# A change to a kernel

A Trainium2 kernel in raw Bass. Each change is traced through the code before it is run; then its result is given, and at the end why.

## The inputs

The reference program's inputs, by name, type and shape:

~~~text
L0_attn_x: float32 [16, 256, 128]
L0_attn_w_in: float32 [384, 128]
L0_attn_w_out: float32 [128, 128]
L0_ffn_gate_w: float32 [8, 128]
L0_ffn_wg: float32 [8, 128, 176]
L0_ffn_wu: float32 [8, 128, 176]
L0_ffn_wd: float32 [8, 176, 128]
L0_ffn_swg: float32 [128, 352]
L0_ffn_swu: float32 [128, 352]
L0_ffn_swd: float32 [352, 128]
L1_attn_Wq: float32 [128, 128]
L1_attn_bq: float32 [128]
L1_attn_Wk: float32 [128, 128]
L1_attn_bk: float32 [128]
L1_attn_Wv: float32 [128, 128]
L1_attn_bv: float32 [128]
L1_attn_Wo: float32 [128, 128]
L1_attn_bo: float32 [128]
L1_attn_rel_bias: float32 [16, 257]
L1_ffn_wqkv: float32 [2, 128, 1536]
L1_ffn_q_scale: float32 [2, 64]
L1_ffn_k_scale: float32 [2, 64]
L1_ffn_wo: float32 [2, 512, 128]
L1_ffn_ln_g: float32 [2, 128]
L1_ffn_ln_b: float32 [2, 128]
L1_ffn_w1: float32 [2, 128, 682]
L1_ffn_b1: float32 [2, 682]
L1_ffn_w2: float32 [2, 341, 128]
L1_ffn_b2: float32 [2, 128]
~~~

## The kernel

This version passes the check below. Parts that the changes do not touch are left out, as marked.

~~~python
import numpy as np
import concourse.bass as bass
from concourse import mybir
from contextlib import ExitStack
F32 = mybir.dt.float32
F32R = mybir.dt.float32r
BF16 = mybir.dt.bfloat16
I32 = mybir.dt.int32
ALU = mybir.AluOpType
ACT = mybir.ActivationFunctionType
AX = mybir.AxisListType
P = 128
NBATCH, SEQ = 16, 256
TPB = SEQ // P
NT = NBATCH * TPB
H, D = 16, 8
WIN = 64
NE, INTER, SHARED = 8, 176, 352
ROUTED = NE * INTER
FEAT = ROUTED + SHARED
FH, FD = 8, 64
INNER = FH * FD
HID = 341
# ... lines 24 to 29 left out
def window_masks():
# ... lines 31 to 34 left out
    first = valid & ((np.arange(P)[:, None] >= WIN) | (k >= WIN))
    return np.stack([first, valid], 1), delta
def shape_constants():
# ... lines 38 to 41 left out
    bias = slopes[None, :, None] * delta[:, None, :].astype(np.float32)
    l0_table = np.where(valid[:, :, None, :], bias[:, None], MASKED).astype(np.float32)
    half = np.arange(0, FD, 2, dtype=np.float32)
# ... lines 45 to 48 left out
    power = (t - SEQ // 2) / np.float32(WIN // 2)
    scale = base[None, :] ** power[:, None]
    scale = np.concatenate([scale, scale], -1).astype(np.float32)
    sign = np.where(np.arange(FD) < FD // 2, -1.0, 1.0).astype(np.float32)
    cos, sin = np.cos(freqs), np.sin(freqs) * sign
    rot = np.stack([cos * scale * 8.0, sin * scale * 8.0, cos / scale, sin / scale], 1)
    rotary = rot.reshape(TPB, P, 4, FD).transpose(1, 0, 2, 3).astype(np.float32)
    select = np.zeros((NE, ROUTED), np.float32)
    select[np.arange(ROUTED) // INTER, np.arange(ROUTED)] = 1.0
    below = (np.arange(NE)[None, :] < np.arange(NE)[:, None]).astype(np.float32)
    return {
        "c_ident": np.eye(P, dtype=np.float32),
        "c_flip": np.eye(P, dtype=np.float32)[::-1].copy(),
        "c_l0_table": l0_table,
# ... lines 63 to 69 stand in the diff
    ctx = ExitStack()
    with ctx:
        X = ctx.enter_context(nc.sbuf_tensor("X", [P, NT, P], F32))
        Y = ctx.enter_context(nc.sbuf_tensor("Y", [P, NT, P], F32))
        S = ctx.enter_context(nc.sbuf_tensor("S", [P, NT, P], F32))
        ident = ctx.enter_context(nc.sbuf_tensor("ident", [P, P], F32))
        wparts = ctx.enter_context(nc.sbuf_tensor("wparts", [P, NT, 3 * NE], F32))
        wgu = ctx.enter_context(nc.sbuf_tensor("wgu", [P, 2, FEAT], F32))
# ... lines 78 to 80 left out
        ps = ctx.enter_context(nc.psum_tensor("ps", [P, 8, 512], F32))
        skew = nc.dram_tensor("skew_scratch", (H, 512), F32, kind="Internal").ap()
        load_inputs(nc, t, X, ident, wgu, wd, sel, experts_loaded)
# ... lines 84 to 91 left out
def load_inputs(nc, t, X, ident, wgu, wd, sel, experts_loaded):
    NR, full = ROUTED // P, SHARED // P
    with nc.semaphore("x_loaded") as x_loaded, nc.Block() as block:
        @block.sync
        def _(sp):
            xv = t["L0_attn_x"].rearrange("b (t p) e -> p (b t) e", p=P)
            for q in range(4):
                sp.dma_start(X[:, 8 * q:8 * q + 8, :], xv[:, 8 * q:8 * q + 8, :]).then_inc(x_loaded, 16)
            sp.dma_start(ident[:, :], t["c_ident"]).then_inc(x_loaded, 16)
# ... lines 101 to 111 left out
def rsqrt(nc, dve, r, v, tmp):
    nc.vector.tensor_scalar(r.bitcast(I32), v.bitcast(I32), -0.5, RSQRT_MAGIC, ALU.mult, ALU.add)
    dve.drain()
    for _ in range(3):
        nc.vector.scalar_tensor_tensor(tmp, v, -0.5, r, ALU.mult, ALU.mult)
        dve.drain()
        nc.vector.tensor_tensor(tmp, tmp, r, ALU.mult)
        dve.drain()
        nc.vector.scalar_tensor_tensor(r, tmp, 1.5, r, ALU.add, ALU.mult)
        dve.drain()
# ... lines 122 to 133 left out
def layernorm(nc, name, X, Y):
    with ExitStack() as c:
# ... lines 136 to 141 left out
        def _(dve):
# ... lines 143 to 151 left out
def router(nc, t, ps, ident, Y, wparts):
    with ExitStack() as c:
# ... lines 154 to 156 left out
        xs = c.enter_context(nc.sbuf_tensor("r_xs", [P, 4, P], F32))
        xT = c.enter_context(nc.sbuf_tensor("r_xT", [P, 512], F32))
        lg = c.enter_context(nc.sbuf_tensor("r_lg", [P, NT, NE], F32))
# ... lines 160 to 165 left out
        sem = lambda n: c.enter_context(nc.semaphore("r_" + n))
        loaded, gate_T, gate_sb, staged, x_T, x_sb, logits, lg_sb, shifted, exped = map(sem, (
# ... lines 168 to 172 left out
        def _(sp):
# ... lines 174 to 178 left out
        def _(pool):
# ... lines 180 to 183 left out
        def _(pe):
# ... lines 185 to 200 left out
        def _(act):
            act.wait_ge(gate_T, 1)
            nc.scalar.activation(gwT[:, :], ps[:, 0, 0:NE], ACT.Copy).then_inc(gate_sb, 1)
            with act.Fori(0, ROUNDS) as i:
                act.wait_ge(x_T, i + 1 + START)
                act.wait_ge(logits, i + START)
                nc.scalar.activation(xT[:, :], ps[:, 1, :], ACT.Copy).then_inc(x_sb, 1)
            act.wait_ge(shifted, 1)
            nc.scalar.activation(lg[:], lg[:], ACT.Exp).then_inc(exped, 1)
        @block.vector
        def _(dve):
# ... lines 212 to 215 left out
            dve.drain()
            bc = lambda a: a[:, :].unsqueeze(2).broadcast_to([P, NT, NE])
            nc.vector.tensor_reduce(st[:, :], lg[:], AX.X, ALU.max)
            dve.drain()
            nc.vector.tensor_tensor(lg[:], lg[:], bc(st), ALU.subtract).then_inc(shifted, 1)
            dve.wait_ge(exped, 1)
            nc.vector.tensor_reduce(st[:, :], lg[:], AX.X, ALU.add)
            dve.drain()
            nc.vector.reciprocal(st[:, :], st[:, :])
            dve.drain()
            nc.vector.tensor_tensor(lg[:], lg[:], bc(st), ALU.mult)
            dve.drain()
            other = lg[:].unsqueeze(2).broadcast_to([P, NT, NE, NE])
            own = lg[:].unsqueeze(3).broadcast_to([P, NT, NE, NE])
# ... lines 230 to 232 left out
            dve.drain()
            dve.wait_ge(loaded, 32)
            nc.vector.tensor_tensor(eq[:], eq[:], lower, ALU.mult)
            dve.drain()
            nc.vector.tensor_tensor(gt[:], gt[:], eq[:], ALU.add)
            dve.drain()
            nc.vector.tensor_reduce(rank[:], gt[:], AX.X, ALU.add)
            dve.drain()
            nc.vector.tensor_scalar(rank[:], rank[:], 1.5, None, ALU.is_lt)
            dve.drain()
            nc.vector.tensor_tensor(wdense[:], lg[:], rank[:], ALU.mult)
            dve.drain()
            nc.vector.tensor_reduce(st[:, :], wdense[:], AX.X, ALU.add)
            dve.drain()
            nc.vector.tensor_scalar(st[:, :], st[:, :], 1e-20, None, ALU.add)
            dve.drain()
            nc.vector.reciprocal(st[:, :], st[:, :])
            dve.drain()
            nc.vector.tensor_tensor(wdense[:], wdense[:], bc(st), ALU.mult)
            dve.drain()
            for v in range(3):
                part = wparts[:, :, NE * v:NE * (v + 1)]
                nc.vector.tensor_copy(rounded[:], wdense[:])
                dve.drain()
                nc.vector.tensor_copy(part, rounded[:])
                dve.drain()
                if v < 2:
                    nc.vector.tensor_tensor(wdense[:], wdense[:], part, ALU.subtract)
                    dve.drain()
# ... lines 262 to 367 stand in the diff
                                 allow_slow_non_contiguous=True).then_inc(b_loaded, 16)
                for j, b in enumerate(("bv", "bo")):
                    sp.dma_start(bvo[:, j, :], t["L1_attn_" + b].unsqueeze(0).broadcast_to([P, P])).then_inc(b_loaded, 16)
                sp.wait_ge(rel_ext, 3)
                sp.dma_start(skew, ext[:, :]).then_inc(rel_out, 16)
                sp.wait_ge(rel_out, 16)
                for tile in range(TPB):
# ... lines 375 to 411 stand in the diff
            for j in range(4):
                last = nc.tensor.transpose(ps[:, 0, j * P:(j + 1) * P], wnat[:, j, :], ident[:, :])
            last.then_inc(wT_ps, 1)
# ... lines 415 to 421 stand in the diff
                    for b in range(8):
                        last = nc.tensor.matmul(ps[:, b, :], flip[:, :], rows[:, b * 512:(b + 1) * 512], start=True, stop=True)
# ... lines 424 to 529 stand in the diff
            act.wait_ge(wT_ps, 1)
            act.wait_ge(zeroed, NZERO)
            nc.scalar.activation(wT[:], ps[:, 0, :].rearrange("p (c e) -> p c e", c=4), ACT.Copy).then_inc(wT_sb, 1)
            if not windowed:
                act.wait_ge(b_loaded, NBL)
# ... lines 535 to 577 stand in the diff
                dve.wait_ge(rel_loaded, 16)
                nc.vector.tensor_copy(ext[:, 127:384], rel[:, ::-1]).then_inc(rel_ext, 1)
                nc.vector.tensor_copy(ext[:, 0:127], rel[:, 256:257].broadcast_to([H, 127])).then_inc(rel_ext, 1)
                nc.vector.tensor_copy(ext[:, 384:512], rel[:, 0:1].broadcast_to([H, 128])).then_inc(rel_ext, 1)
# ... lines 582 to 660 stand in the diff
    N = 512
    ROUNDS = NBATCH * SEQ // N
    wgu, wd, sel, loaded = weights
    HBUF = 3
    with ExitStack() as c:
        sb = lambda n, s, d=F32: c.enter_context(nc.sbuf_tensor("e_" + n, s, d))
        sem = lambda n: c.enter_context(nc.semaphore("e_" + n))
        wgu_hi, wgu_lo = sb("wgu_hi", [P, 2, FEAT], F32R), sb("wgu_lo", [P, 2, FEAT], F32R)
        wd_hi, wd_lo = sb("wd_hi", [P, NC, P], F32R), sb("wd_lo", [P, NC, P], F32R)
        sel16 = sb("sel16", [3 * NE, ROUTED], BF16)
        xs = sb("xs", [P, 4, P])
        ws = sb("ws", [P, 4, 3 * NE])
        xT = sb("xT", [P, 2, 2, N], F32R)
        wT = sb("wT", [3 * NE, 2, N], BF16)
# ... lines 675 to 679 left out
        (w_hi, w_lo, sel_sb, staged, x_T, x_hi, x_lo, w_T, w_sb, gate_ps, up_ps, route_ps, gate_sb, h1, h2, h_hi,
         h_lo, down, out_sb, out_T, x_new) = map(sem, (
# ... lines 682 to 692 left out
        def exists(i):
            return not isinstance(i, int) or 0 <= i < ROUNDS
        def after(eng, signal, count):
            if not isinstance(count, int) or count > 0:
                eng.wait_ge(signal, count)
        @block.sync
        def _(sp):
            def stage(i):
                sp.dma_start(xs[:], Y[:, bass.ds(i * 4, 4), :]).then_inc(staged, 16)
                sp.dma_start(ws[:], wparts[:, bass.ds(i * 4, 4), :]).then_inc(staged, 16)
# ... lines 703 to 707 left out
            sp.wait_ge(staged, 32 * ROUNDS)
        @block.tensor
        def _(pe):
# ... lines 711 to 766 left out
        def _(act):
# ... lines 768 to 808 left out
        def _(pool):
            def part(i, parity):
                if exists(i):
                    for b in range(NC):
                        n = CH[b][1]
                        pool.wait_ge(h_hi, i * NC + b + 1)
                        nc.gpsimd.tensor_tensor(hh[0:n, b % HBUF, 1, :], h[0:n, b % HBUF, :],
                                                hh[0:n, b % HBUF, 0, :].bitcast(F32), ALU.subtract).then_inc(h_lo, 1)
            rounds(pool, part)
        @block.vector
        def _(dve):
# ... lines 820 to 857 left out
def inner_layers(nc, t, ps, ident, Y):
    KW = 2 * WIN
    N = 512
    MLP_ROUNDS = NBATCH * SEQ // N
    TILES = NBATCH * TPB
    CH = chunks(HID)
    NC = len(CH)
    with ExitStack() as c:
        sb = lambda n, s: c.enter_context(nc.sbuf_tensor("i_" + n, s, F32))
        sem = lambda n: c.enter_context(nc.semaphore("i_" + n))
# ... lines 868 to 879 left out
        qk = sb("qk", [P, TPB, 2, FH, FD])
# ... lines 881 to 885 left out
        qT = sb("qT", [P, 4, P])
        kT = sb("kT", [P, 4, WIN + SEQ])
        V = sb("V", [P, 2, 2, TPB, INNER])
        prob = sb("prob", [P, TPB, FH, KW])
        nmax = sb("nmax", [P, TPB, FH])
        den = sb("den", [P, TPB, FH])
        probT = sb("probT", [P, 1024])
        oT = sb("oT", [P, 4, P])
# ... lines 894 to 916 left out
        NZERO = 4
        def sequences(eng, part):
            part(-1, 1)
            part(0, 0)
            with eng.Fori(0, (NBATCH - 4) // 2) as r:
                part(r * 2 + 1, 1)
                part(r * 2 + 2, 0)
            for i in range(NBATCH - 3, NBATCH + 1):
                part(i, i % 2)
        def tile_at(i, k, ahead):
            return i + (k + ahead) // TPB, (k + ahead) % TPB
        def exists(i):
            return not isinstance(i, int) or 0 <= i < NBATCH
# ... lines 930 to 938 left out
        def _(sp):
# ... lines 940 to 944 left out
            with sp.Fori(0, DEPTH) as l:
# ... lines 946 to 954 left out
                for j in range(2):
                    at = j * HID
# ... lines 957 to 978 left out
        def _(pool):
# ... lines 980 to 983 left out
            with pool.Fori(0, DEPTH) as l:
# ... lines 985 to 993 left out
                def normalise(i, k):
                    pool.wait_ge(inverted, (l * NBATCH + i) * TPB + k + 1)
                    nc.gpsimd.tensor_tensor(prob[:, k], prob[:, k],
                                            den[:, k].unsqueeze(2).broadcast_to([P, FH, KW]),
                                            ALU.mult).then_inc(normed, 1)
                def part(i, parity):
                    for k in range(TPB):
                        if exists(i + 1):
                            rotate(i + 1, k)
                        if exists(i):
                            normalise(i, k)
# ... lines 1005 to 1045 left out
                def score(i, k):
                    for h in range(FH):
                        r, u = FD * (h % 2), h // 2
                        keys = kT[r:r + FD, u].rearrange("p (b w) -> p b w", w=WIN)
                        for a in range(2):
                            if a:
                                window = keys[:, 2 * k + 1:2 * k + 3]
                            else:
                                window = keys[:, 2 * k + 1:(2 * k - 1 if k else None):-1]
                            last = nc.tensor.matmul(ps[WIN * a:WIN * (a + 1), 2 + h % 2, u * KW:(u + 1) * KW],
                                                    qT[r:r + FD, u, WIN * a:WIN * (a + 1)], window, start=True, stop=True)
                    last.then_inc(scores, 1)
# ... lines 1058 to 1065 left out
                def sums(i, k, parity):
                    m = count(i, k)
                    pe.wait_ge(zeroed, NZERO)
                    pe.wait_ge(v_sb, m + 1 + CREDIT)
                    pe.wait_ge(o_sb, m + CREDIT)
                    pe.wait_ge(pT_sb, m + 1 + CREDIT)
                    for h in range(FH):
                        slot = h % 2 * 4 + h // 2
                        for a in range(2):
                            last = nc.tensor.matmul(ps[FD * (h % 2):FD * (h % 2 + 1), 6, h // 2 * P + WIN * a:h // 2 * P + WIN * (a + 1)],
                                                    V[:, parity, 1 - a, k, FD * h:FD * (h + 1)],
                                                    probT[:, slot * P + WIN * a:slot * P + WIN * (a + 1)],
                                                    start=True, stop=True)
                    last.then_inc(pv_done, 1)
# ... lines 1080 to 1180 left out
                def exp(i, k):
                    act.wait_ge(max_done, count(i, k) + 1)
                    for h in range(FH):
                        last = nc.scalar.activation(prob[:, k, h, :], prob[:, k, h, :], ACT.Exp,
                                                    bias=nmax[:, k, h:h + 1], accum_out=den[:, k, h:h + 1])
                    last.then_inc(exped, 1)
                def keep_probT(i, k):
                    act.wait_ge(p_T, count(i, k) + 1 + CREDIT)
                    nc.scalar.activation(probT[:, :].rearrange("p (b q) -> p b q", b=2), ps[:, 4:6, :],
                                         ACT.Copy).then_inc(pT_sb, 1)
# ... lines 1191 to 1193 left out
                def part(i, parity):
                    for k in range(TPB):
                        last, ahead = tile_at(i, k, -1), tile_at(i, k, 1)
                        if exists(i + 1):
                            keep_qk(i + 1, k)
                        if exists(last[0]):
                            keep_probT(*last)
                        if exists(i):
                            exp(i, k)
                        if exists(last[0]):
                            keep_sums(*last)
                        if exists(i + 1):
                            keep_v(i + 1, k, 1 - parity)
                        if exists(ahead[0]):
                            keep_qkT(*ahead)
# ... lines 1209 to 1280 left out
                def invert(i, k):
                    dve.wait_ge(exped, count(i, k) + 1)
                    nc.vector.reciprocal(den[:, k], den[:, k]).then_inc(inverted, 1)
# ... lines 1284 to 1338 left out
        sem = lambda n: c.enter_context(nc.semaphore("f_" + n))
# ... lines 1340 to 1385 left out
~~~

## The check

Each version is built for the chip and then run in the instruction-level simulator with its race detector on. The run must end, and the outputs must be finite and agree with the reference within bounds. A version can fail by a data race, a semaphore race, a deadlock, NaN or inf, wrong values, a read of memory that it has not written, or a refusal by the build. The simulator fills memory that was never written with NaN and refuses most reads of bytes that still belong to an earlier tile. The race detector takes semaphore waits and drains, with what follows from them, as order. Queue order serves between TensorE's matmuls and transposes, except in the row-tile case below; on another engine it does not order a compute instruction's write after an earlier compute instruction's read, whatever the distance. It also counts as data races, when nothing orders them, two engines on one PSUM bank and 32-partition quadrant, reads included; two matmuls from different row tiles of one tiling mode into one bank and quadrant; and two Pool instructions in which different Q7 cores both read or both write the same 16 partitions, the cores being counted from each operand's start partition. A wait on an engine's compute instruction covers its earlier compute instructions. Most reads of SBUF or PSUM bytes last written under another tensor's name are refused, padding included.

## Change 1, to the kernel above

~~~diff
--- before.py
+++ after.py
@@ -63,7 +63,7 @@
         "c_ffn_mask": ffn_mask,
         "c_rotary": rotary,
         "c_select": np.tile(select, (3, 1)),
-        "c_heads": np.repeat(np.eye(H, dtype=np.float32), D, 0),
+        "c_quad": np.tile(np.repeat(np.eye(4, dtype=np.float32), D, 0), (4, 1)),
         "c_below": np.broadcast_to(below.reshape(1, NE * NE), (P, NE * NE)).copy(),
     }
 def build_kernel(nc, t, out):
@@ -262,106 +262,83 @@
 def head_attention(nc, name, windowed, t, ps, ident, Y, S, skew):
     KW = 2 * WIN if windowed else SEQ
     HG = 1024 // KW
-    GPT = H // HG
-    G = TPB * GPT
+    NU = H // HG
+    U = TPB * NU
+    UNITS = NBATCH * U
+    TILES = NBATCH * TPB
     PAD = WIN if windowed else 0
-    NBUF = 4
     SCALE = float(1.0 / np.sqrt(np.float32(D)))
     NVT = 2 if windowed else 1
-    HB = 512 // KW
+    KT = 1 if windowed else TPB
+    AHEAD, NBUF = 4, 5
     QG = 4
-    NQ = H // QG
+    XX = HG // 2
     with ExitStack() as c:
         sb = lambda n, s: c.enter_context(nc.sbuf_tensor(name + "_" + n, s, F32))
         sem = lambda n: c.enter_context(nc.semaphore(name + "_" + n))
         wnat = sb("wnat", [P, 4, P])
         wT = sb("wT", [P, 4, P])
-        heads = sb("heads", [P, H])
+        own = sb("own", [P, QG])
         table = sb("table", [P, TPB, H, KW])
-        xs = sb("xs", [P, TPB, P])
-        xT = sb("xT", [P, PAD + SEQ])
+        xT = sb("xT", [P, 2, PAD + SEQ])
         qT = sb("qT", [P, 2, SEQ])
         kT = sb("kT", [P, SEQ])
-        kM = sb("kM", [P, 2, H, PAD + SEQ])
-        V = sb("V", [P, 2, NVT, TPB, NQ, QG, 40])
+        kM = sb("kM", [P, 2, QG, PAD + SEQ])
+        V = sb("V", [P, 2, NVT, TPB, 4, QG, 40])
+        ones = sb("ones", [P, QG, 40])
         prob = sb("prob", [P, NBUF, HG, KW])
-        nmax = sb("nmax", [P, NBUF, HG])
-        den = sb("den", [P, NBUF, HG])
-        probT = sb("probT", [P, 2, 1024])
-        oT = sb("oT", [P, P])
+        top = sb("top", [P, NBUF, HG])
+        probT = sb("probT", [P, 4, 1024])
+        rden = sb("rden", [P, P])
+        oT = sb("oT", [P, 2, P])
         bvo = sb("bvo", [P, 2, P])
         if not windowed:
-            bqk = sb("bqk", [P, 2])
+            bqk = sb("bqk", [P, 3])
             rel = sb("rel", [H, 257])
             ext = sb("ext", [H, 512])
             flip = sb("flip", [P, P])
             rel_loaded, rel_ext, rel_out, rel_in, flipped, turned, bq_scaled = map(sem, (
                 "rel_loaded", "rel_ext", "rel_out", "rel_in", "flipped", "turned", "bq_scaled"))
-        (w_loaded, b_loaded, zeroed, wT_ps, wT_sb, staged, aux_ps, aux_free, masked, scores, biased, max_done,
-         exped, inverted, normed, p_T, pT_sb, pv_done, o_sb) = map(sem, (
-            "w_loaded", "b_loaded", "zeroed", "wT_ps", "wT_sb", "staged", "aux_ps", "aux_free", "masked", "scores",
-            "biased", "max_done", "exped", "inverted", "normed", "p_T", "pT_sb", "pv_done", "o_sb"))
+        (w_loaded, b_loaded, zeroed, wT_ps, wT_sb, aux_ps, aux_free, k_sb, masked, scores, biased, max_done,
+         shifted, exped, p_T, pT_sb, pv, o_sb) = map(sem, (
+            "w_loaded", "b_loaded", "zeroed", "wT_ps", "wT_sb", "aux_ps", "aux_free", "k_sb", "masked", "scores",
+            "biased", "max_done", "shifted", "exped", "p_T", "pT_sb", "pv", "o_sb"))
         block = c.enter_context(nc.Block())
         NWL = 64 if not windowed else 32
-        if windowed:
-            AHEAD = 2
-            FRONT = [(0, "A", "x"), (0, "B", "qk"), (1, "C", "v")]
-            MASKS = {1: (0, 1), 2: (2, 3)}
-        else:
-            AHEAD = 3
-            FRONT = [(0, "B", "x"), (1, "B", "qk"), (3, "B", "v")]
-            MASKS = {2: (0,), 3: (1,), 4: (2,), 5: (3,)}
-        JOBS = [(g, s, kind, -1, 0) for g, s, kind in FRONT]
-        for tile in range(TPB):
-            at = (tile + 1) * GPT - 1 + 2
-            JOBS.append((at % G, "C", "y", at // G, tile))
-        JOBS.sort(key=lambda j: (j[0], j[1], j[2]))
-        def has(i, job):
-            return not isinstance(i, int) or 0 <= i - job[3] < NBATCH
-        def jobs_before(i):
-            if isinstance(i, int):
-                return len(FRONT) + sum(has(j, job) for j in range(i) for job in JOBS)
-            return i * len(JOBS) + (jobs_before(1) - len(JOBS))
-        def jobs_at(i, g, slots):
-            count = 0
-            for job in JOBS:
-                if has(i, job):
-                    if job[0] == g and job[1] in slots:
-                        yield jobs_before(i) + count, job[2], i - job[3], job[4]
-                    count += 1
-        def job_of(i, kind):
-            if isinstance(i, int) and i == 0:
-                return [job[2] for job in FRONT].index(kind) + 1
-            return jobs_before(i - 1) + [job[2] for job in JOBS if has(i - 1, job)].index(kind) + 1
-        def sequences(eng, part):
-            part(0, 0)
-            with eng.Fori(0, (NBATCH - 2) // 2) as r:
-                part(r * 2 + 1, 1)
-                part(r * 2 + 2, 0)
-            part(NBATCH - 1, 1)
-            part(NBATCH, 0)
+        NBL = 32 if windowed else 16 * 6
+        NZERO = 5 + (2 if windowed else 0)
+        AT = {"x": -7, "qk": -6, "v": 0} if windowed else {"x": -8, "qk": -7, "v": -3}
+        FIRST = AT["x"]
+        LAST = UNITS + 4
+        JOBS = sorted([(i * U + AT[kind], 0, kind, i, 0) for i in range(NBATCH) for kind in AT]
+                      + [((T + 1) * NU + 3, 1, "y", T // TPB, T % TPB) for T in range(TILES)])
+        def jobs_at(step, place):
+            return [(n, kind, i, tile) for n, (s, p, kind, i, tile) in enumerate(JOBS) if (s, p) == (step, place)]
+        def job_of(kind, i, tile=0):
+            return [j[2:] for j in JOBS].index((kind, i, tile)) + 1
+        def unit(n):
+            T, u = n // NU, n % NU
+            half, pair = u % 2, u // 2
+            return T // TPB, T % TPB, pair, half
+        def head(n, b, xx):
+            _, _, pair, half = unit(n)
+            return QG * (2 * half + b) + XX * pair + xx
         def after(eng, signal, count):
-            if not isinstance(count, int) or count > 0:
+            if count > 0:
                 eng.wait_ge(signal, count)
-        def group_at(i, g, ahead):
-            at = g + ahead
-            return i + at // G, at % G, i * G + at
-        def exists(i):
-            return not isinstance(i, int) or 0 <= i < NBATCH
-        NBL = 32 if windowed else 16 * 6
         @block.sync
         def _(sp):
             if windowed:
                 wi = t["L0_attn_w_in"].rearrange("(c p) e -> p c e", p=P)
                 sp.dma_start(wnat[:, 0:3, :], wi).then_inc(w_loaded, 16)
                 sp.dma_start(wnat[:, 3, :], t["L0_attn_w_out"]).then_inc(w_loaded, 16)
-                sp.dma_start(heads[:, :], t["c_heads"]).then_inc(b_loaded, 16)
+                sp.dma_start(own[:, :], t["c_quad"]).then_inc(b_loaded, 16)
                 sp.dma_start(table[:], t["c_l0_table"]).then_inc(b_loaded, 16)
             else:
                 sp.dma_start(rel[:, :], t["L1_attn_rel_bias"]).then_inc(rel_loaded, 16)
                 for j, w in enumerate(("Wq", "Wk", "Wv", "Wo")):
                     sp.dma_start(wnat[:, j, :], t["L1_attn_" + w]).then_inc(w_loaded, 16)
-                sp.dma_start(heads[:, :], t["c_heads"]).then_inc(b_loaded, 16)
+                sp.dma_start(own[:, :], t["c_quad"]).then_inc(b_loaded, 16)
                 sp.dma_start(flip[:, :], t["c_flip"]).then_inc(b_loaded, 16)
                 for j, b in enumerate(("bq", "bk")):
                     sp.dma_start(bqk[:, j:j + 1], t["L1_attn_" + b].unsqueeze(1),
@@ -375,37 +352,38 @@
                     after(sp, flipped, tile)
                     src = bass.AP(tensor=skew.tensor, offset=skew.offset + P - P * tile,
                                   ap=[[1, P], [512, H], [1, SEQ]])
-                    sp.dma_start(prob[:].rearrange("p n a k -> p (n a) k"), src).then_inc(rel_in, 16)
-            def stage(i):
-                sp.dma_start(xs[:], Y[:, bass.ds(i * TPB, TPB), :]).then_inc(staged, 16)
-            stage(0)
-            for i in range(1, 3):
-                sp.wait_ge(aux_ps, job_of(i - 1, "x"))
-                stage(i)
-            with sp.Fori(3, NBATCH) as i:
-                sp.wait_ge(aux_ps, job_of(i - 1, "x"))
-                stage(i)
-            sp.wait_ge(staged, 16 * NBATCH)
-        NZERO = 3 if windowed else 1
+                    sp.dma_start(prob[:, 0:4].rearrange("p n a k -> p (n a) k"), src).then_inc(rel_in, 16)
+                sp.wait_ge(rel_in, 16 * TPB)
+            sp.wait_ge(w_loaded, NWL)
+            sp.wait_ge(b_loaded, NBL)
         @block.gpsimd
         def _(pool):
             nc.gpsimd.memset(V[:], 0.0).then_inc(zeroed, 1)
+            nc.gpsimd.memset(ones[:], 0.0)
+            pool.drain()
+            for x in range(QG):
+                nc.gpsimd.memset(ones[:, x, 0:D], 1.0).then_inc(zeroed, 1)
             if windowed:
-                nc.gpsimd.memset(xT[:, 0:PAD], 0.0).then_inc(zeroed, 1)
+                nc.gpsimd.memset(xT[:, :, 0:PAD], 0.0).then_inc(zeroed, 1)
                 nc.gpsimd.memset(kM[:, :, :, 0:PAD], 0.0).then_inc(zeroed, 1)
-            def normalise(n, slot):
-                pool.wait_ge(inverted, n + 1)
+            pool.wait_ge(b_loaded, NBL)
+            pool.wait_ge(zeroed, NZERO)
+            def mask_keys(i):
+                pool.wait_ge(k_sb, i + 1)
+                nc.gpsimd.tensor_tensor(kM[:, i % 2, :, PAD:PAD + SEQ], kT[:, :].unsqueeze(1).broadcast_to([P, QG, SEQ]),
+                                        own[:, :].unsqueeze(2).broadcast_to([P, QG, SEQ]), ALU.mult).then_inc(masked, 1)
+            def shift(n):
+                slot = n % NBUF
+                pool.wait_ge(max_done, n + 1)
                 s = prob[:, slot]
-                nc.gpsimd.tensor_tensor(s, s, den[:, slot].unsqueeze(2).broadcast_to([P, HG, KW]),
-                                        ALU.mult).then_inc(normed, 1)
-            def part(i, parity):
-                for g in range(G):
-                    seq, gg, n = group_at(i, g, AHEAD - 1)
-                    if exists(seq):
-                        normalise(n, gg % NBUF)
-            for g in range(AHEAD - 1):
-                normalise(g, g)
-            sequences(pool, part)
+                nc.gpsimd.tensor_tensor(s, s, top[:, slot].unsqueeze(2).broadcast_to([P, HG, KW]),
+                                        ALU.subtract).then_inc(shifted, 1)
+            mask_keys(0)
+            for n in range(UNITS):
+                i, r = divmod(n + (3 if windowed else 4), U)
+                if r == 0 and 1 <= i < NBATCH:
+                    mask_keys(i)
+                shift(n)
         @block.tensor
         def _(pe):
             pe.wait_ge(w_loaded, NWL)
@@ -415,7 +393,7 @@
             pe.wait_ge(wT_sb, 1)
             if not windowed:
                 pe.wait_ge(b_loaded, NBL)
-                rows = prob[:].rearrange("p n a k -> p (n a k)")
+                rows = prob[:, 0:4].rearrange("p n a k -> p (n a k)")
                 for tile in range(TPB):
                     pe.wait_ge(rel_in, 16 * (tile + 1))
                     after(pe, turned, tile)
@@ -424,106 +402,99 @@
                     last.then_inc(flipped, 1)
                 pe.wait_ge(turned, TPB)
             pe.wait_ge(zeroed, NZERO)
-            def job(before, kind, i, parity, tile):
-                after(pe, aux_free, before)
+            def job(n, kind, i, tile):
+                after(pe, aux_free, n)
+                par = i % 2
                 if kind == "x":
-                    pe.wait_ge(staged, 16 * (i + 1))
                     for k in range(TPB):
-                        last = nc.tensor.transpose(ps[:, 6, k * P:(k + 1) * P], xs[:, k, :], ident[:, :])
+                        last = nc.tensor.transpose(ps[:, 7, k * P:(k + 1) * P], Y[:, i * TPB + k, :], ident[:, :])
                 elif kind == "qk":
                     for j in range(2):
-                        last = nc.tensor.matmul(ps[:, 6, j * SEQ:(j + 1) * SEQ], wT[:, j, :], xT[:, PAD:PAD + SEQ],
+                        last = nc.tensor.matmul(ps[:, 7, j * SEQ:(j + 1) * SEQ], wT[:, j, :], xT[:, par, PAD:PAD + SEQ],
                                                 start=True, stop=True)
                 elif kind == "v":
                     for v in range(NVT):
                         for k in range(TPB):
                             at = PAD + P * k - WIN * v
-                            last = nc.tensor.matmul(ps[:, 6, (v * TPB + k) * P:(v * TPB + k + 1) * P],
-                                                    xT[:, at:at + P], wT[:, 2, :], start=True, stop=True)
+                            last = nc.tensor.matmul(ps[:, 7, (v * TPB + k) * P:(v * TPB + k + 1) * P],
+                                                    xT[:, par, at:at + P], wT[:, 2, :], start=True, stop=True)
                 else:
-                    pe.wait_ge(o_sb, i * TPB + tile + 1)
-                    last = nc.tensor.matmul(ps[:, 6, 0:P], oT[:, :], wT[:, 3, :], start=True, stop=True)
+                    T = i * TPB + tile
+                    pe.wait_ge(o_sb, T + 1)
+                    last = nc.tensor.matmul(ps[:, 7, 0:P], oT[:, T % 2, :], wT[:, 3, :], start=True, stop=True)
                 last.then_inc(aux_ps, 1)
-            def score(i, g, n, parity, banks):
-                tile, h0 = g // GPT, (g % GPT) * HG
-                if 0 in banks:
-                    after(pe, biased, n - 1)
-                    after(pe, masked, i * NQ + (h0 + HG) // QG)
-                for b in banks:
-                    h, bank = h0 + b * HB, 2 * (g % 2) + b
+            def score(n):
+                i, tile, pair, half = unit(n)
+                after(pe, biased, n - 1)
+                pe.wait_ge(masked, i + 1)
+                pe.wait_ge(aux_free, job_of("qk", i))
+                par = i % 2
+                for b in range(2):
+                    g = 32 * (2 * half + b)
+                    bank = 2 * (n % 2) + b
                     if windowed:
-                        for half in range(2):
-                            at = WIN * (2 * tile + half)
-                            last = nc.tensor.matmul(ps[WIN * half:WIN * (half + 1), bank, :], qT[:, parity, at:at + WIN],
-                                                    kM[:, parity, h:h + HB, at:at + KW], start=True, stop=True)
+                        for w in range(2):
+                            at = WIN * (2 * tile + w)
+                            last = nc.tensor.matmul(ps[WIN * w:WIN * (w + 1), bank, :], qT[g:g + 32, par, at:at + WIN],
+                                                    kM[g:g + 32, par, :, at:at + KW], start=True, stop=True,
+                                                    tile_position=(g, WIN * w))
                     else:
-                        last = nc.tensor.matmul(ps[:, bank, :], qT[:, parity, P * tile:P * (tile + 1)],
-                                                kM[:, parity, h:h + HB, :], start=True, stop=True)
-                if 1 in banks:
-                    last.then_inc(scores, 1)
-            def transposes(g, n):
+                        last = nc.tensor.matmul(ps[:, bank, :], qT[g:g + 32, par, P * tile:P * (tile + 1)],
+                                                kM[g:g + 32, par, XX * pair:XX * (pair + 1), :], start=True, stop=True,
+                                                tile_position=(g, 0))
+                last.then_inc(scores, 1)
+            def transposes(n):
                 after(pe, pT_sb, n)
-                pe.wait_ge(normed, n + 1)
-                flat = prob[:, g % NBUF].rearrange("p a k -> p (a k)")
+                pe.wait_ge(exped, n + 1)
+                flat = prob[:, n % NBUF].rearrange("p a k -> p (a k)")
                 for b in range(8):
                     last = nc.tensor.transpose(ps[:, 4 + b // 4, (b % 4) * P:(b % 4 + 1) * P],
                                                flat[:, b * P:(b + 1) * P], ident[:, :])
                 last.then_inc(p_T, 1)
-            def values(parity, v, k, h):
-                group = V[:, parity, v, k, h // QG].rearrange("p x d -> p (x d)")
-                return group[:, 32 * (h % QG):32 * (h % QG) + 32]
-            def sums(i, g, n, parity):
-                tile, h0 = g // GPT, (g % GPT) * HG
-                if g % GPT == 0:
+            def sums(m, part):
+                i, tile, pair, _ = unit(2 * m)
+                par = i % 2
+                if pair == 0 and part == 0:
                     after(pe, o_sb, i * TPB + tile)
-                if g == 0:
-                    pe.wait_ge(aux_free, job_of(i, "v"))
-                pe.wait_ge(pT_sb, n + 1)
-                for q in range(HG // QG):
-                    rows = slice(32 * (h0 // QG + q), 32 * (h0 // QG + q + 1))
-                    if windowed:
-                        for half in range(2):
-                            for x in range(QG):
-                                a = q * QG + x
-                                last = nc.tensor.matmul(ps[rows, 7, WIN * half:WIN * (half + 1)],
-                                                        values(parity, 1 - half, tile, h0 + a),
-                                                        probT[:, g % 2, a * P + WIN * half:a * P + WIN * (half + 1)],
-                                                        start=(x == 0), stop=(x == QG - 1))
-                    else:
-                        for x in range(QG):
-                            for k in range(TPB):
-                                b = (q * QG + x) * TPB + k
-                                last = nc.tensor.matmul(ps[rows, 7, 0:P], values(parity, 0, k, h0 + q * QG + x),
-                                                        probT[:, g % 2, b * P:(b + 1) * P],
-                                                        start=(x == 0 and k == 0), stop=(x == QG - 1 and k == TPB - 1))
-                if g % GPT == GPT - 1:
-                    last.then_inc(pv_done, 1)
-            def part(i, parity):
-                for g in range(G):
-                    def small(slots):
-                        for before, kind, seq, tile in jobs_at(i, g, slots):
-                            job(before, kind, seq, parity ^ (kind != "y"), tile)
-                    seq, gg, n = group_at(i, g, AHEAD)
-                    par = parity ^ (g + AHEAD >= G)
-                    small("A")
-                    if exists(seq):
-                        score(seq, gg, n, par, (0,))
-                    small("B")
-                    if exists(seq):
-                        score(seq, gg, n, par, (1,))
-                    small("C")
-                    if exists(i):
-                        transposes(g, i * G + g)
-                    small("D")
-                    seq, gg, n = group_at(i, g, -1)
-                    if exists(seq):
-                        sums(seq, gg, n, parity ^ (g == 0))
-                    small("E")
-            for before, (_, _, kind) in enumerate(FRONT):
-                job(before, kind, 0, 0, 0)
-            for g in range(AHEAD):
-                score(0, g, g, 0, (0, 1))
-            sequences(pe, part)
+                    pe.wait_ge(aux_free, job_of("v", i))
+                pe.wait_ge(pT_sb, 2 * m + 2)
+                for xx in range(part * XX // 2, (part + 1) * XX // 2):
+                    x = XX * pair + xx
+                    first, final = x == 0, x == QG - 1
+                    for k in range(KT):
+                        for w in range(2 if windowed else 1):
+                            for g in range(4):
+                                src = probT[:, (2 * m + g // 2) % 4]
+                                at = (((g % 2) * XX + xx) * KT + k) * P
+                                if windowed:
+                                    vals = V[:, par, 1 - w, tile, g].rearrange("p x d -> p (x d)")
+                                    cols = slice(WIN * w, WIN * (w + 1))
+                                else:
+                                    vals = V[:, par, 0, k, g].rearrange("p x d -> p (x d)")
+                                    cols = slice(0, P)
+                                nc.tensor.matmul(ps[32 * g:32 * g + 32, 6, cols], vals[:, 32 * x:32 * x + 32],
+                                                 src[:, at + cols.start:at + cols.stop],
+                                                 start=(first and k == 0 and cols.start == 0), stop=False,
+                                                 tile_position=(0, 32 * g))
+                        for g in range(4):
+                            src = probT[:, (2 * m + g // 2) % 4]
+                            at = (((g % 2) * XX + xx) * KT + k) * P
+                            last = nc.tensor.matmul(ps[32 * g:32 * g + 32, 6, P:2 * P],
+                                                    ones[:].rearrange("p x d -> p (x d)")[:, 32 * x:32 * x + 32],
+                                                    src[:, at:at + P], start=False, stop=(final and k == KT - 1),
+                                                    tile_position=(0, 32 * g))
+                last.then_inc(pv, 1)
+            for step in range(FIRST, LAST):
+                for n, kind, i, tile in jobs_at(step, 0):
+                    job(n, kind, i, tile)
+                if 0 <= step + AHEAD < UNITS:
+                    score(step + AHEAD)
+                if 0 <= step < UNITS:
+                    transposes(step)
+                if 0 <= step - 2 < UNITS:
+                    sums((step - 2) // 2, step % 2)
+                for n, kind, i, tile in jobs_at(step, 1):
+                    job(n, kind, i, tile)
         @block.scalar
         def _(act):
             nc.scalar.preload_act_table(ACT.Exp)
@@ -535,43 +506,51 @@
                 for tile in range(TPB):
                     act.wait_ge(flipped, tile + 1)
                     nc.scalar.activation(table[:, tile], ps[:].rearrange("p b (a k) -> p (b a) k", k=KW), ACT.Copy).then_inc(turned, 1)
-            def job(before, kind, parity):
+                act.wait_ge(bq_scaled, 1)
+            def job(n, kind, i, tile):
+                act.wait_ge(aux_ps, n + 1)
+                par = i % 2
                 if kind == "x":
-                    act.wait_ge(aux_ps, before + 1)
-                    nc.scalar.activation(xT[:, PAD:PAD + SEQ], ps[:, 6, 0:SEQ], ACT.Copy).then_inc(aux_free, 1)
-            def exp(n, slot):
-                act.wait_ge(max_done, n + 1)
-                for a in range(HG):
-                    last = nc.scalar.activation(prob[:, slot, a, :], prob[:, slot, a, :], ACT.Exp,
-                                                bias=nmax[:, slot, a:a + 1], accum_out=den[:, slot, a:a + 1])
-                last.then_inc(exped, 1)
-            def copy_sums(count):
-                act.wait_ge(pv_done, count)
-                nc.scalar.activation(oT[:, :], ps[:, 7, 0:P], ACT.Copy).then_inc(o_sb, 1)
-            def part(i, parity):
-                for g in range(G):
-                    seq, gg, _ = group_at(i, g, -2)
-                    if gg % GPT == GPT - 1 and exists(seq):
-                        copy_sums(seq * TPB + gg // GPT + 1)
-                    for before, kind, _, _ in jobs_at(i, g, "A"):
-                        job(before, kind, parity ^ (kind != "y"))
-                    seq, gg, n = group_at(i, g, AHEAD - 1)
-                    if exists(seq):
-                        exp(n, gg % NBUF)
-                    for before, kind, _, _ in jobs_at(i, g, "BC"):
-                        job(before, kind, parity ^ (kind != "y"))
-                    if exists(i):
-                        n = i * G + g
-                        act.wait_ge(p_T, n + 1)
-                        nc.scalar.activation(probT[:, g % 2, :].rearrange("p (b n) -> p b n", b=2), ps[:, 4:6, :],
-                                             ACT.Copy).then_inc(pT_sb, 1)
-                    for before, kind, _, _ in jobs_at(i, g, "DE"):
-                        job(before, kind, parity ^ (kind != "y"))
-            for before, (_, _, kind) in enumerate(FRONT):
-                job(before, kind, 0)
-            for g in range(AHEAD - 1):
-                exp(g, g)
-            sequences(act, part)
+                    nc.scalar.activation(xT[:, par, PAD:PAD + SEQ], ps[:, 7, 0:SEQ], ACT.Copy).then_inc(aux_free, 1)
+                elif kind == "qk":
+                    after(act, masked, i)
+                    q, k = ps[:, 7, 0:SEQ], ps[:, 7, SEQ:2 * SEQ]
+                    if windowed:
+                        nc.scalar.activation(kT[:, :], k, ACT.Copy).then_inc(k_sb, 1)
+                        nc.scalar.activation(qT[:, par, :], q, ACT.Copy, scale=SCALE).then_inc(aux_free, 1)
+                    else:
+                        nc.scalar.activation(kT[:, :], k, ACT.Identity, bias=bqk[:, 1:2]).then_inc(k_sb, 1)
+                        nc.scalar.activation(qT[:, par, :], q, ACT.Identity, bias=bqk[:, 2:3], scale=SCALE).then_inc(aux_free, 1)
+                elif kind == "v":
+                    if windowed:
+                        for v in range(NVT):
+                            for k in range(TPB):
+                                src = ps[:, 7, (v * TPB + k) * P:(v * TPB + k + 1) * P]
+                                last = nc.scalar.activation(V[:, par, v, k, :, :, 0:D],
+                                                            src.rearrange("p (g x d) -> p g x d", g=4, x=QG), ACT.Copy)
+                        last.then_inc(aux_free, 1)
+                else:
+                    nc.scalar.activation(S[:, i * TPB + tile, :], ps[:, 7, 0:P], ACT.Copy).then_inc(aux_free, 1)
+            def exp(n):
+                act.wait_ge(shifted, n + 1)
+                s = prob[:, n % NBUF].rearrange("p a k -> p (a k)")
+                nc.scalar.activation(s, s, ACT.Exp).then_inc(exped, 1)
+            def keep_probT(n):
+                act.wait_ge(p_T, n + 1)
+                after(act, pv, 2 * ((n - 4) // 2) + 2)
+                nc.scalar.activation(probT[:, n % 4].rearrange("p (b n) -> p b n", b=2), ps[:, 4:6, :],
+                                     ACT.Copy).then_inc(pT_sb, 1)
+            for step in range(FIRST, LAST):
+                for n, kind, i, tile in jobs_at(step, 0):
+                    if windowed or kind != "v":
+                        job(n, kind, i, tile)
+                if 0 <= step + 1 < UNITS:
+                    exp(step + 1)
+                if 0 <= step < UNITS:
+                    keep_probT(step)
+                if windowed:
+                    for n, kind, i, tile in jobs_at(step, 1):
+                        job(n, kind, i, tile)
         @block.vector
         def _(dve):
             if not windowed:
@@ -582,79 +561,56 @@
             dve.wait_ge(b_loaded, NBL)
             dve.wait_ge(zeroed, NZERO)
             if not windowed:
+                nc.vector.tensor_scalar_mul(bqk[:, 2:3], bqk[:, 0:1], SCALE).then_inc(bq_scaled, 1)
                 dve.wait_ge(turned, TPB)
-            def job(before, kind, i, parity, tile):
-                if kind == "x":
-                    return
-                dve.wait_ge(aux_ps, before + 1)
-                if kind == "qk":
-                    q, k = ps[:, 6, 0:SEQ], ps[:, 6, SEQ:2 * SEQ]
-                    if windowed:
-                        nc.vector.tensor_scalar_mul(qT[:, parity, :], q, SCALE)
-                        last = nc.vector.tensor_copy(kT[:, :], k)
-                    else:
-                        nc.vector.tensor_scalar(qT[:, parity, :], q, bqk[:, 0:1], SCALE, ALU.add, ALU.mult)
-                        last = nc.vector.tensor_scalar(kT[:, :], k, bqk[:, 1:2], None, ALU.add)
-                elif kind == "v":
-                    for v in range(NVT):
-                        for k in range(TPB):
-                            split = lambda a: a.rearrange("p (g x d) -> p g x d", g=NQ, x=QG)
-                            src = split(ps[:, 6, (v * TPB + k) * P:(v * TPB + k + 1) * P])
-                            dst = V[:, parity, v, k, :, :, 0:D]
-                            if windowed:
-                                last = nc.vector.tensor_copy(dst, src)
-                            else:
-                                last = nc.vector.tensor_tensor(dst, src, split(bvo[:, 0, :]), ALU.add)
-                else:
-                    dst = S[:, bass.ds(i * TPB + tile, 1), :]
-                    src = ps[:, 6, 0:P].unsqueeze(1)
-                    if windowed:
-                        last = nc.vector.tensor_copy(dst, src)
-                    else:
-                        last = nc.vector.tensor_tensor(dst, src, bvo[:, 1:2, :], ALU.add)
-                last.then_inc(aux_free, 1)
-            def mask_keys(parity, quarters):
-                for r in quarters:
-                    own = heads[:, QG * r:QG * (r + 1)].unsqueeze(2).broadcast_to([P, QG, SEQ])
-                    nc.vector.tensor_tensor(kM[:, parity, QG * r:QG * (r + 1), PAD:PAD + SEQ],
-                                            kT[:, :].unsqueeze(1).broadcast_to([P, QG, SEQ]), own,
-                                            ALU.mult).then_inc(masked, 1)
-            def bias_max(g, n):
-                tile, h0, slot = g // GPT, (g % GPT) * HG, g % NBUF
+            def add_bias(n, slot):
+                i, tile, pair, half = unit(n)
                 dve.wait_ge(scores, n + 1)
-                s = prob[:, slot]
-                nc.vector.tensor_tensor(s.rearrange("p (b a) k -> p b (a k)", b=2),
-                                        ps[:, 2 * (g % 2):2 * (g % 2) + 2, :],
-                                        table[:, tile, h0:h0 + HG, :].rearrange("p (b a) k -> p b (a k)", b=2),
+                after(dve, p_T, n - NBUF + 1)
+                heads = table[:, tile].rearrange("p (g x) k -> p g x k", x=QG)
+                nc.vector.tensor_tensor(prob[:, slot].rearrange("p (b x) k -> p b x k", b=2),
+                                        ps[:, 2 * (n % 2):2 * (n % 2) + 2, :].rearrange("p b (x k) -> p b x k", k=KW),
+                                        heads[:, 2 * half:2 * half + 2, XX * pair:XX * (pair + 1), :],
                                         ALU.add).then_inc(biased, 1)
+            def row_max(n, slot):
+                nc.vector.tensor_reduce(top[:, slot], prob[:, slot], AX.X, ALU.max).then_inc(max_done, 1)
+            def normalise(T):
+                dve.wait_ge(pv, (T + 1) * NU)
+                after(dve, aux_ps, job_of("y", (T - 2) // TPB, T % 2) if T >= 2 else 0)
+                nc.vector.reciprocal(rden[:, :], ps[:, 6, P:2 * P])
                 dve.drain()
-                nc.vector.tensor_reduce(nmax[:, slot], s, AX.X, ALU.max, negate=True).then_inc(max_done, 1)
-            def invert(n, slot):
-                dve.wait_ge(exped, n + 1)
-                nc.vector.reciprocal(den[:, slot], den[:, slot]).then_inc(inverted, 1)
-            def part(i, parity):
-                for g in range(G):
-                    for before, kind, at, tile in jobs_at(i, g, "AB"):
-                        job(before, kind, at, parity ^ (kind != "y"), tile)
-                    if exists(i + 1) and g in MASKS:
-                        mask_keys(1 - parity, MASKS[g])
-                    seq, gg, n = group_at(i, g, AHEAD)
-                    if exists(seq):
-                        bias_max(gg, n)
-                    seq, gg, n = group_at(i, g, AHEAD - 1)
-                    if exists(seq):
-                        invert(n, gg % NBUF)
-                    for before, kind, at, tile in jobs_at(i, g, "CDE"):
-                        job(before, kind, at, parity ^ (kind != "y"), tile)
-            for before, (_, _, kind) in enumerate(FRONT):
-                job(before, kind, 0, 0, 0)
-            dve.drain()
-            mask_keys(0, range(NQ))
-            for g in range(AHEAD):
-                bias_max(g, g)
-            for g in range(AHEAD - 1):
-                invert(g, g)
-            sequences(dve, part)
+                nc.vector.tensor_tensor(oT[:, T % 2, :], ps[:, 6, 0:P], rden[:, :], ALU.mult).then_inc(o_sb, 1)
+                dve.drain()
+            def job(n, kind, i, tile):
+                dve.wait_ge(aux_ps, n + 1)
+                if kind == "v":
+                    for k in range(TPB):
+                        split = lambda a: a.rearrange("p (g x d) -> p g x d", g=4, x=QG)
+                        last = nc.vector.tensor_tensor(V[:, i % 2, 0, k, :, :, 0:D], split(ps[:, 7, k * P:(k + 1) * P]),
+                                                       split(bvo[:, 0, :]), ALU.add)
+                    last.then_inc(aux_free, 1)
+                elif kind == "y":
+                    nc.vector.tensor_tensor(S[:, i * TPB + tile, :], ps[:, 7, 0:P], bvo[:, 1, :], ALU.add).then_inc(aux_free, 1)
+            for step in range(FIRST, LAST):
+                T, r = divmod(step - 1, NU)
+                if r == 0 and 1 <= T <= TILES:
+                    normalise(T - 1)
+                if not windowed:
+                    for a, kind, i, tile in jobs_at(step - 1, 1):
+                        job(a, kind, i, tile)
+                n = step + AHEAD
+                if 0 <= n < UNITS:
+                    add_bias(n, n % NBUF)
+                if not windowed:
+                    for a, kind, i, tile in jobs_at(step, 0):
+                        if kind == "v":
+                            job(a, kind, i, tile)
+                dve.drain()
+                if 0 <= n < UNITS:
+                    row_max(n, n % NBUF)
+            if not windowed:
+                for a, kind, i, tile in jobs_at(LAST - 1, 1):
+                    job(a, kind, i, tile)
 def experts(nc, t, ps, ident, X, Y, S, wparts, weights):
     CH = chunks(FEAT)
     NC, NR = len(CH), ROUTED // P
~~~

### Trace

1. The diff, in order.
- `c_heads` becomes `c_quad`, [128, 4].
- Sizes become unit based: `NBUF` 5, `XX`, `KT`, `UNITS`.
- Buffers: `kM` shrinks to 4 slots. `xT` and `oT` get two slots and `probT` four. `ones`, `rden`, `top` and `own` are new; `xs`, `den` and `nmax` go.
- Semaphores: `staged`, `inverted`, `normed` and `pv_done` go; `k_sb`, `shifted` and `pv` come.
- A global `JOBS` list replaces the looped schedule.
- SP: staging goes and `rel_in` targets `prob[:, 0:4]`.
- Pool: `ones`, `mask_keys`, `shift`.
- PE: aux jobs move to bank 7; scores are row tiled; sums and denominators share bank 6.
- ACT: qk, windowed v/y, one exp per unit.
- DVE: `add_bias`, `row_max`, `normalise`.

2. Sizes. Windowed: KW 128, HG 8, XX 4, NU 2, U 4, UNITS 64. Full: KW 256, HG 4, XX 2, NU 4, U 8, UNITS 128. `kM` falls from 16 to 4 heads, 24 KiB less in the full layer, against about 15 KiB added (`prob` 4, `probT` 8, the rest small). Space shrinks.

3. Do the masks and heads agree? `own[p, x]` is 1 when (p % 32)//8 == x. A score reads rows g..g+31 with g = 32(2·half+b), so slot x is head 4(2·half+b)+x. `add_bias` takes `heads[:, 2*half:2*half+2, XX*pair:...]`, the same head. The moving operand has 4·128 or 2·256 = 512 columns, one bank. They agree.

4. Do different row tiles share a bank? Bank is 2(n%2)+b. NU is even, so n%2 equals half, and bank 2·half+b always meets row tile 32(2·half+b). Unit n+2 meets the same tile, and `after(pe, biased, n - 1)` orders its writes after the reads of unit n. The windowed halves use partitions 0–63 and 64–127. Row starts 0/32/64/96 are those the Trainium skill's tensor engine page allows, and the positions match the operands. No conflict.

5. Does the accumulation in bank 6 survive? For x=0, k=0, the w=0 matmul of each g has `start` true; w=1 and `ones` have it false. The Trainium skill's PSUM page says the first clears the bits of the whole 2 KiB bank on its quadrant, so columns 64–127 and 128–255 are then overwritten and later added to. No second start occurs in that tile. The 40-wide rows sliced at 32x put head x at 40x−32x = 8x; neighbours at 40(x+1) and 40(x−1) fall outside for x up to 3. The `ones` product therefore puts each denominator on its own head's rows.
`at = (((g%2)*XX+xx)*KT+k)*P` matches flat blocks a·KT+k. `sums` at step 2 is m=0, part 0, and at step 3 part 1. Each tile gives NU increments of `pv`, which `pv, (T + 1) * NU` waits for. The values hold.

6. Are all the bytes read written first? `ones` is zeroed, drained, then 8 columns per x set; NZERO is 5 (V and four), plus 2 pads when windowed, and PE, ACT and DVE wait for it. Both parities of the `xT` and `kM` pads are filled. `bqk[:, 2:3]` is written before `bq_scaled`, on which ACT waits; DVE issues it before waiting on `turned`, so ACT's table copies cause no cycle. `b_loaded` gets 2 or 6 increments of 16, equal to NBL.

7. `prob`, `top`, `probT`. `add_bias(n)` waits `p_T` ≥ n−4: unit n−5 is transposed, hence exponentiated, shifted and reduced. That frees its slot and `top` too. A drain stands between `add_bias` and `row_max`. `keep_probT(4)` waits `pv` ≥ 2, both parts of m=0; n=5 gives 2 also, n=6 gives 4. The transposes wait `pT_sb` ≥ n for banks 4 and 5. The initial relative-bias rows in slots 0–3 are consumed before `turned`, on which DVE waits.

8. Is `qT[:, i%2]` rewritten under scores of sequence i−2? `masked` ≥ i alone gives, windowed, only up to unit 4i−7. The last reader is unit 4i−5. ACT also waits `aux_ps` of the qk matmul, issued at PE step 4i−6, after score(4i−3). A wait covers that engine's earlier work, so the reader is done. In the full layer the qk matmul, at 8i−7, follows score(8i−4), beyond 8i−9.

9. The other double buffers.
- `kT`: `masked` ≥ i before the rewrite.
- `kM`: `mask_keys(i)` follows `shift(4i-4)`, whose scores pass unit 4i−5; in the full layer `shift(8i-5)` passes 8i−9.
- `xT`: x(i) at 4i−7 follows v(i−2) at 4i−8 on PE, and ACT waits `aux_ps`. One step, but enough.
- `V`: v(i) at 4i follows the last sums of i−2 at 4i−3; full, 8i−3 against 8i−7. The first new sums wait `aux_free` of v.
- `oT`: `normalise(T)` waits `aux_ps` of y(T−2), the same slot.

10. Bank 7 and `aux_free`. In the full layer ACT and DVE both increment it. PE job n waits count n, and its consumer waits `aux_ps` ≥ n+1, so increment n+1 cannot precede increment n. The waits are met in one order. Each engine walks `JOBS` in list order: DVE takes place 1 of step−1, then place 0 of step.

11. Deadlock. At PE step s: score(s+4) needs bias s+2 (DVE step s−2); transposes(s) need exp(s) (ACT s−1), from max(s) (DVE s−4). DVE step s needs score(s+4), issued at the same PE step before the transposes, and `p_T` ≥ s from step s−1. `normalise` at step T·NU+1 needs the sums of that PE step, which do not need DVE's later part of the step. The next tile's sums start at T·NU+2. Mask i, windowed, needs ACT step 4i−6 and shift(4i−4), from DVE 4i−8, while score(4i) wants it at PE 4i−4. For i=1: mask after shift(0), score(4) at step 0. In the full layer x at 8i−8 needs y of 8i−9, taken early in DVE step 8i−8; that needs only PE steps through 8i−9.
Tail: last `y` at UNITS+3, included by LAST; DVE's trailing loop takes it. No cycle.

12. `normalise` and operands. The reciprocal is drained before the product, and the product drained after, so `rden` is safe. The product has one PSUM input. Pool touches SBUF only, always from partition 0. In place of the negated bias, `shift` subtracts the maximum before Exp; each denominator is at least 1. The q path gives scale·q + scale·bq, as before.

13. Forecast: every rewrite found has a wait behind it. The riskiest new access is the flagless denominator and second-half matmul into bank 6, closed by the x=0 start clearing the whole bank on each quadrant, followed by `qT`, closed by `aux_ps`. What remains is possible builder objection to the 32-row by 64-column tile positions, which the Trainium skill does not exclude. A pass is expected.

Verdict before the run: it passes the check (chance of passing: 77 in 100).

### Result

The version passed the check. It also gave the right result on a Trainium2 chip.

## Why change 1 passed

A near version failed with a data race:

~~~text
PsumBankConflict: PSUM bank conflict (core 0): PE WRITE(ps) and the earlier Activation READ(ps) both use PSUM bank 7, partitions 0-31, and nothing orders them: the earlier instruction is Activation instruction #17 and engine PE is only synchronized with Activation instructions through #15.
Prior Instruction I-3582 : ACT Activation out=[dt.float32@a0_kT_set:[[256, 128], [1, 256]]] in=[dt.float32@ps_set+3840:[[4096, 128], [1, 256]], 0, 1, 0] func=ActivationFunctionType.Copy  update:S[a0_k_sb]++1
[cut]
~~~

From that version to this one (the hunks that bear on the fault; 3 others are left out):

~~~diff
--- before.py
+++ after.py
@@ -428,4 +428,5 @@
                 after(pe, biased, n - 1)
                 pe.wait_ge(masked, i + 1)
+                pe.wait_ge(aux_free, job_of("qk", i))
                 par = i % 2
                 for b in range(2):
@@ -516,10 +517,9 @@
                     q, k = ps[:, 7, 0:SEQ], ps[:, 7, SEQ:2 * SEQ]
                     if windowed:
-                        nc.scalar.activation(qT[:, par, :], q, ACT.Copy, scale=SCALE)
                         nc.scalar.activation(kT[:, :], k, ACT.Copy).then_inc(k_sb, 1)
+                        nc.scalar.activation(qT[:, par, :], q, ACT.Copy, scale=SCALE).then_inc(aux_free, 1)
                     else:
-                        nc.scalar.activation(qT[:, par, :], q, ACT.Identity, bias=bqk[:, 2:3], scale=SCALE)
                         nc.scalar.activation(kT[:, :], k, ACT.Identity, bias=bqk[:, 1:2]).then_inc(k_sb, 1)
-                    act.sem_inc(aux_free, 1)
+                        nc.scalar.activation(qT[:, par, :], q, ACT.Identity, bias=bqk[:, 2:3], scale=SCALE).then_inc(aux_free, 1)
                 elif kind == "v":
                     if windowed:
~~~

The place most likely to break is bank 7, which all auxiliary jobs share. The qk job reads it twice on ACT: `k` into `kT`, then `q` into `qT`. PE writes the bank again after `after(pe, aux_free, n)`, so `aux_free` must mean that both reads have finished. Here `.then_inc(aux_free, 1)` sits on the `qT` activation, the later read, and a wait on it covers the earlier one.

The near version read `q` first, then `k`, and raised `aux_free` with a separate `act.sem_inc(aux_free, 1)`. Its message names the `kT` copy, instruction #17, at `ps_set+3840`, which is 7·512+256: the `k` half of bank 7. PE was ordered only through #15. The PE write is not named; likely it is the next job in `JOBS`, the v matmuls of sequence 0. The Trainium skill's PSUM page states the rule: an increment on a trailing nop is no completion signal; attach it to the producing engine instruction or, for a standalone barrier, put it on a drain. The message treats `sem_inc` that way.

Since `k_sb` now fires before the `qT` write, `masked` no longer covers `qT`; `pe.wait_ge(aux_free, job_of("qk", i))` in `score` orders that read.

The trace in hindsight. Correct, but the decisive point was only partly closed. Step 10 counts `aux_free` and shows that increment n+1 cannot precede increment n; it never asks whether the increment follows both qk reads of bank 7, which is where the near version failed. Step 8 closes only the rewrite of `qT` by `aux_ps`; the first read of new `qT` rests on the `aux_free` wait in `score`, which no step quotes. 

Step 13 leaves open a "possible builder objection" to the tile positions; the pass settles it, and the chip run gave right values with them. No step rests on left-out lines.

To carry over. When one semaphore frees a PSUM bank after several reads by one engine, check that its increment is attached to the last reading engine instruction or to a later compute instruction of that engine, not to a separate sequencer increment with no drain or covering wait before it. If those reads are reordered, check which wait still covers each result.
